# A change to a kernel

A Trainium2 kernel in raw Bass. Each change is traced through the code before it is run; then its result is given, and at the end why.

## The inputs

The reference program's inputs, by name, type and shape:

~~~text
x: float32 [2, 1024, 256]
ctx_768: float32 [2, 77, 192]
L0_attn_W_in: float32 [2064, 256]
L0_attn_b_in: float32 [2064]
L0_attn_in_ln_w: float32 [256]
L0_attn_in_ln_b: float32 [256]
L0_attn_W_out: float32 [256, 512]
L0_attn_out_ln_w: float32 [256]
L0_attn_out_ln_b: float32 [256]
L0_attn_smear_factor: float32 [16]
L0_attn_log_scale: float32 [16]
L0_xattn_Wq: float32 [256, 1024]
L0_xattn_Wk: float32 [192, 1024]
L0_xattn_Wv: float32 [192, 1024]
L0_xattn_Wout: float32 [1024, 256]
L0_xattn_bout: float32 [256]
L0_ffn_gate_w: bfloat16 [32, 256]
L0_ffn_bias: float32 [32]
L0_ffn_W1: bfloat16 [32, 256, 128]
L0_ffn_W3: bfloat16 [32, 256, 128]
L0_ffn_W2: bfloat16 [32, 128, 256]
L0_ffn_sw1: bfloat16 [128, 256]
L0_ffn_sw3: bfloat16 [128, 256]
L0_ffn_sw2: bfloat16 [256, 128]
L1_attn_Wq: float32 [256, 1024]
L1_attn_Wk: float32 [256, 256]
L1_attn_Wv: float32 [256, 256]
L1_attn_Wo: float32 [1024, 256]
L1_xattn_Wq: float32 [256, 256]
L1_xattn_bq: float32 [256]
L1_xattn_Wkv: float32 [512, 192]
L1_xattn_bkv: float32 [512]
L1_xattn_Wo: float32 [256, 256]
L1_xattn_bo: float32 [256]
L1_ffn_Ws1: float32 [256, 128]
L1_ffn_Ws2: float32 [128, 256]
L1_ffn_W1: float32 [8, 256, 128]
L1_ffn_W2: float32 [8, 128, 256]
L1_ffn_Wr: float32 [256, 8]
L2_attn_Wq: float32 [256, 256]
L2_attn_Wk: float32 [256, 256]
L2_attn_Wv: float32 [256, 256]
L2_attn_Wo: float32 [256, 256]
L2_xattn_Wq: float32 [256, 256]
L2_xattn_Wk: float32 [256, 192]
L2_xattn_Wv: float32 [256, 192]
L2_xattn_Wo: float32 [256, 256]
L2_xattn_bo: float32 [256]
L2_ffn_prototypes: float32 [32, 256]
L2_ffn_B: float32 [32, 16, 256]
L2_ffn_A: float32 [32, 256, 16]
L2_ffn_bias: float32 [32, 256]
L2_ffn_temp: float32 []
L3_attn_W_dq: float32 [128, 256]
L3_attn_W_uq: float32 [256, 128]
L3_attn_W_dkv: float32 [128, 256]
L3_attn_W_uk: float32 [256, 128]
L3_attn_W_uv: float32 [256, 128]
L3_attn_W_o: float32 [256, 256]
L3_xattn_g_x: float32 [256]
L3_xattn_b_x: float32 [256]
L3_xattn_g_c: float32 [192]
L3_xattn_b_c: float32 [192]
L3_xattn_Wq: float32 [256, 1024]
L3_xattn_Wk: float32 [192, 1024]
L3_xattn_Wv: float32 [192, 1024]
L3_xattn_Wo: float32 [1024, 256]
L3_ffn_ln_scale: float32 [256]
L3_ffn_ln_bias: float32 [256]
L3_ffn_attn_w: float32 [256, 256]
L3_ffn_attn_b: float32 [256]
L3_ffn_gate_w: float32 [8, 256]
L3_ffn_w1: float32 [8, 256, 1024]
L3_ffn_b1: float32 [8, 1024]
L3_ffn_w2: float32 [8, 1024, 256]
L3_ffn_b2: float32 [8, 256]
L3_ffn_next_w: float32 [256, 256]
L3_ffn_next_b: float32 [256]
~~~

## The kernel

This version passes the check below. Parts that the changes do not touch are left out, as marked.

~~~python
from contextlib import ExitStack, contextmanager
import concourse.bass as bass
from concourse import mybir
F32 = mybir.dt.float32
BF16 = mybir.dt.bfloat16
ALU = mybir.AluOpType
ACT = mybir.ActivationFunctionType
AX = mybir.AxisListType
P = 128
D = 256
DC = D // P
B, T = 2, 1024
N = B * T
NT = N // P
TB = T // P
M = 77
CTX = 192
# ... lines 18 to 33 left out
    def __init__(self, eng, sem, n, turn):
        self.eng, self.sem, self.n, self.turn, self.at = eng, sem, n, turn, 0
# ... lines 36 to 39 left out
    def value(self, at=None):
        return self.turn * self.n + (self.at if at is None else at)
    def wait(self, at=None):
# ... lines 43 to 45 left out
class Phase:
    def __init__(self, k, name):
        self.k, self.name, self.ctx, self.sems, self.s = k, name, ExitStack(), [], {}
    def sb(self, name, shape, dt=F32):
        return self.ctx.enter_context(self.k.nc.sbuf_tensor(f"{self.name}_{name}", shape, dt))
    def sem(self, name):
        s = self.k.nc.alloc_semaphore(f"{self.name}_{name}")
        self.sems.append(s)
        return s
    def sems_of(self, names):
        self.s.update({n: self.sem(n) for n in names.split()})
# ... lines 57 to 66 left out
    def __init__(self, ph, x_in, x_out, xt_out, bias=None, pre=None):
        self.ph, self.x_in, self.x_out, self.xt_out, self.bias, self.pre = ph, x_in, x_out, xt_out, bias, pre
        k = ph.k
        self.y = k.ps[:, 2:4, :].rearrange("p b (t d) -> p (b t) d", d=D)
        self.y_of = lambda g: self.y
        self.own_y = True
        self.by_head = None
        self.tp = k.ps[:, 4:6, :]
        self.xin = ph.sb("xin", [P, GT, D])
        self.r = ph.sb("r", [P, GT, D])
        self.stats = ph.sb("stats", [P, GT, 6])
        self.mv = ph.sb("mv", [P, GT, 2])
        self.ve = ph.sb("ve", [P, GT])
        self.gap = ph.sb("gap", [P, 1])
        self.sd = ph.sb("sd", [P, GT])
        self.rs = ph.sb("rs", [P, GT])
        self.xn = ph.sb("xn", [P, GT, D])
        self.xts = ph.sb("xts", [P, DC, GN])
        ph.sems_of("y_ready xin_ld r_done chain ve_ready sd_ready xn_ready xn_turned xts_ready x_st xt_st")
        self.norms = 2 if pre else 1
        self.n_chain = (self.norms - 1) * (3 * GT + 3) + (bias is not None) + 2 * GT + 1
    def load(self, sp, g):
        ph = self.ph
        after(sp, ph.s["r_done"], g)
        sp.dma_start(self.xin[:], self.x_in[ds(g * GN, GN), :].rearrange("(t p) d -> p t d", p=P)).then_inc(ph.s["xin_ld"], 16)
    def store(self, pool, g):
        ph = self.ph
# ... lines 94 to 102 left out
    def _norm(self, dve, ch, g, n, src, dst, done=None):
        ph = self.ph
# ... lines 105 to 125 left out
        ph = self.ph
# ... lines 127 to 153 left out
        ph = self.ph
# ... lines 155 to 162 left out
        ph = self.ph
# ... lines 164 to 253 left out
    def __init__(self, tiles, scores, mask_at, maxima, exps, turns, values, group, first, last):
        self.tiles, self.scores, self.mask_at, self.maxima, self.exps = tiles, scores, mask_at, maxima, exps
        self.turns, self.values, self.group, self.first, self.last = turns, values, group, first, last
def causal_units(dh):
    per = min(TB, 512 // dh)
    units = []
# ... lines 260 to 270 left out
    units = []
# ... lines 272 to 275 left out
        scores = [(j * step, n_blocks * M, t, kb[0] * M) for j, t in enumerate(tiles)]
        turns = [[(j * step + n * M, M, n * 512 + j * P) for j in range(GT)] for n in range(n_blocks)]
        values = [[(n * 512 + j * P, kb[n]) for n in range(n_blocks)] for j in range(GT)]
        exps = [(j, j * step, j * step + n_blocks * M) for j in range(GT)]
# ... lines 280 to 283 left out
def attention(k, name, units, heads, dk, dh, qt, kt, v_all, o_all, kv_of=1, n_keys=N, key_rows=P):
    nc = k.nc
    cross = units[0].mask_at is None
    HB = min(2, heads)
    turns = heads // HB
    U = len(units)
# ... lines 290 to 293 left out
    before = [sum(len(u.turns) for u in units[:i]) for i in range(U + 1)]
    G = before[-1]
    OG = units[-1].group + 1
    per = units[0].per
    with Phase(k, name) as ph:
        nslot = HB if small else 1
        qs = ph.sb("q", [kd, nslot, kc, N])
        ks = ph.sb("k", [kd, nslot, kc, n_keys])
        vs = ph.sb("v", [key_rows, HB, nblk, dh]) if small else None
        probs = ph.sb("probs", [P, 2, 1024])
        pt = ph.sb("pt", [P, 2, 1024])
        nmax = ph.sb("nmax", [P, 2, GT])
        sums = ph.sb("sums", [P, 2, per])
# ... lines 307 to 310 left out
        S = [k.ps[:, 0:2, :].rearrange("p b c -> p (b c)"), k.ps[:, 2:4, :].rearrange("p b c -> p (b c)")]
        TP = [k.ps[:, 4, :], k.ps[:, 5, :]]
        O = [k.ps[:, 6, :], k.ps[:, 7, :]]
        steps = [(p, u) for p in range(HB) for u in range(U)]
        W = HB * U
        def groups_before(n):
            return (n // U) * G + before[n % U]
        with nc.Block() as block:
# ... lines 319 to 340 left out
                        pool.sem_inc(ph.s["passed"], 1)
                        pool.tensor_copy(vs[:, p, :, :], v_all[0:key_rows, :, ds(kh * dh, dh)]).then_inc(v_ready[p], 1)
            @block.tensor
            def _(pe):
                pe.sem_inc(ph.s["values"], W)
                with times(pe, turns) as t:
                    base = t * W
                    def scores(n):
                        p, i = steps[n]
                        u = units[i]
                        if i == 0:
                            pe.wait_ge(q_ld[p], 16 * t + 16)
                            pe.wait_ge(k_ld[p], 16 * t + 16)
                        pe.wait_ge(ph.s["exps"], base + n + 1)
                        s = S[n % 2]
                        for c0, w, tile, key in u.scores:
                            own = u.mask_at is not None and c0 <= u.mask_at < c0 + w
                            for c in range(kc):
                                ins = pe.matmul(s[:, c0:c0 + w], qs[:, p, c, tile * P:(tile + 1) * P], ks[:, p, c, key:key + w],
                                                start=c == 0, stop=c == kc - 1 and not own)
                            if own:
                                ins = pe.matmul(s[:, u.mask_at:u.mask_at + P], k.ident_b[:], k.mask[:], start=False, stop=True)
                        ins.then_inc(ph.s["scores"], 1)
                    def turn(n):
# ... lines 365 to 368 left out
                        for a, group in enumerate(u.turns):
                            pe.wait_ge(ph.s["moved"], t * (HB * G) + g0 + a + 1)
                            for src, rows, dst in group:
                                at = dst % 512
                                ins = pe.transpose(TP[(g0 + a) % 2][0:rows, at:at + P], probs[:, n % 2, src:src + rows], k.ident[:])
                            ins.then_inc(ph.s["turned"], 1)
                    def values(n):
                        p, i = steps[n]
                        u = units[i]
                        if i == 0 and small:
                            pe.wait_ge(v_ready[p], t + 1)
                        pe.wait_ge(ph.s["moved"], t * (HB * G) + groups_before(n) + len(u.turns) + 2)
                        og = p * OG + u.group
                        if u.first:
                            pe.wait_ge(ph.s["normed"], t * (HB * OG) + og + 1)
                        for j, blocks in enumerate(u.values):
                            o = O[og % 2][:, (u.slot + j) * dh:(u.slot + j + 1) * dh]
                            for a, (src, blk) in enumerate(blocks):
                                v = vs[:, p, blk, :] if small else v_all[0:key_rows, blk, :]
                                ins = pe.matmul(o, pt[0:key_rows, n % 2, src:src + P], v, start=a == 0, stop=a == len(blocks) - 1)
                        ins.then_inc(ph.s["values"], 1)
# ... lines 390 to 399 left out
                act.sem_inc(ph.s["exps"], 2)
# ... lines 401 to 414 left out
            def _(dve):
                dve.sem_inc(ph.s["moved"], 2)
                dve.sem_inc(ph.s["normed"], 2)
                with times(dve, turns) as t:
                    base = t * W
                    def maximum(n):
                        p, i = steps[n]
                        u = units[i]
                        dve.wait_ge(ph.s["scores"], base + n + 1)
                        if cross:
                            w = u.maxima[0][1]
                            src = S[n % 2][:, 0:GT * u.step].rearrange("p (j c) -> p j c", j=GT)[:, :, 0:w]
# ... lines 427 to 430 left out
                    def move(n):
# ... lines 432 to 434 left out
                        dve.wait_ge(ph.s["values"], base + W + max(n - 1, 0))
                        for a, group in enumerate(u.turns):
                            dve.wait_ge(ph.s["turned"], t * (HB * G) + g0 + a + 1)
                            rows = group[0][1]
                            lo, w = group[0][2], len(group) * P
                            dve.tensor_copy(pt[0:rows, n % 2, lo:lo + w], TP[(g0 + a) % 2][0:rows, 0:w]).then_inc(ph.s["moved"], 1)
                    def norm(n):
# ... lines 442 to 446 left out
                        dve.wait_ge(ph.s["exps"], base + n + 3)
                        dve.wait_ge(ph.s["values"], base + W + n + 1)
                        dve.reciprocal(rsum[:, og % 2, :], sums[:, og % 2, :]).then_inc(ph.s["recips"], 1)
                        dve.wait_ge(ph.s["recips"], t * (HB * OG) + og + 1)
                        tile0 = u.tiles[-1] - per + 1
                        src = O[og % 2][:, 0:per * dh].rearrange("p (t d) -> p t d", d=dh)
                        h = t * HB + p
                        dst = o_all[:, tile0:tile0 + per, ds(h * dh, dh)]
                        dve.tensor_tensor(dst, src, rsum[:, og % 2, :, None].to_broadcast([P, per, dh]), ALU.mult).then_inc(ph.s["normed"], 1)
# ... lines 456 to 463 left out
F16 = mybir.dt.float16
class Stack:
    def __init__(self, dh, q_parts, k_parts, rows, max_rows, m0, m_row, m_chunk, q_fill=1.0):
        self.dh, self.q_parts, self.k_parts, self.rows, self.max_rows = dh, q_parts, k_parts, rows, max_rows
        self.m0, self.m_row, self.m_chunk, self.q_fill = m0, m_row, m_chunk, q_fill
STACK_32 = Stack(32, [(0, 0, "h"), (0, 32, "h"), (0, 64, "l")], [(0, 0, "h"), (0, 32, "l"), (0, 64, "h")], [104], 102, 96, 102, 0)
STACK_16 = Stack(16, [(0, 0, "h"), (0, 16, "h"), (0, 32, "l"), (0, 48, "l")], [(0, 0, "h"), (0, 16, "l"), (0, 32, "h"), (0, 48, "l")],
                 [68], 66, 64, 66, 0, q_fill=0.0)
STACK_64 = Stack(64, [(0, 0, "h"), (0, 64, "h"), (1, 0, "l")], [(0, 0, "h"), (0, 64, "l"), (1, 0, "h")], [128, 66], 128, 64, 64, 1)
QC = 512
class Step:
    def __init__(self, turn, batch, q0, heads, firsts, merge, units):
        self.turn, self.batch, self.q0, self.heads = turn, batch, q0, heads
        self.firsts, self.merge, self.units = firsts, merge, units
class First:
    def __init__(self, p, tile, n, step, key, w, chunk, masked):
        self.p, self.tile, self.n, self.step, self.key, self.w, self.chunk, self.masked = p, tile, n, step, key, w, chunk, masked
class Second:
# ... lines 482 to 493 stand in the diff
    for t in range(H // G):
        for b in range(B):
            for c in range(T // QC):
                firsts = [First(p, i, 1, w, d * QC, w, d, d == c)
# ... lines 498 to 504 stand in the diff
    for t in range(H // G):
        for b in range(B):
# ... lines 507 to 513 stand in the diff
    MR = P // G
    own_sums = dh < MR
    C = len(stack.rows)
    R = stack.m_row
    GQ = QC // P
    KR = plan.key_rows
    KH = G if kv_of == 1 else 1
    steps, units = plan.steps, plan.units
# ... lines 522 to 559 stand in the diff
                def load(tb):
                    st = steps[2 * tb]
                    slot = tb % LOADS
                    if tb >= LOADS:
                        sp.wait_ge(s_["b_done"], PR * plan.first_unit[2 * (tb - LOADS) + 2])
                    h0, b = st.heads[0], st.batch
                    sp.sem_inc(s_["loading"], 1)
                    hk = h0 // kv_of
                    for c, r0, part in stack.q_parts:
                        rows = q[part][h0 * dh:(h0 + G) * dh].rearrange("(h d) n -> d h n", d=dh)
                        for g in range(GB):
                            sp.dma_start(qs[r0:r0 + dh, slot, c, g, :, :], rows[:, :, b * T + g * QC:b * T + (g + 1) * QC]).then_inc(ld[slot], 16)
                    for c, r0, part in stack.k_parts:
                        rows = kk[part][hk * dh:(hk + KH) * dh].rearrange("(h d) n -> d h n", d=dh)
                        sp.dma_start(ks[r0:r0 + dh, slot, :, c, :], rows[:, :, b * plan.n_keys:(b + 1) * plan.n_keys]).then_inc(ld[slot], 16)
                    if q_pos is not None:
                        for g in range(GB):
                            rows = q_pos[h0:h0 + G, :, b * T + g * QC:b * T + (g + 1) * QC]
                            sp.dma_start(qs[99:102, slot, 0, g, :, :], rows.rearrange("h r n -> r h n")).then_inc(ld[slot], 16)
# ... lines 579 to 625 stand in the diff
                        for j in range(f.n):
                            col = j * f.step
                            q0 = (f.tile + j) * P
                            ins = pe.matmul(sa[:, col:col + f.w], qs[0:stack.max_rows, slot, 0, st.q0 // QC, f.p, q0:q0 + P],
# ... lines 630 to 702 stand in the diff
                    if n >= SLOTS:
                        act.wait_ge(s_["values"], n - SLOTS + 1)
                    for pr in range(PR):
                        x = n * PR + pr
                        act.wait_ge(s_["b_done"], x + 1)
                        act.activation(probs[:, n % SLOTS, 2 * pr:2 * pr + 2, 0:w], SB[x % 2][:, :, 0:w], ACT.Exp).then_inc(s_["exps"], 1)
                    if u.first and s:
                        evacuate(s - 1)
# ... lines 711 to 762 stand in the diff
        tail_bias = ph.sb("bias", [P, D]) if bias is not None else None
        own = [ph.sb("ln_w", [P, D]), ph.sb("ln_b", [P, D])] if pre else None
        tail = Tail(ph, x_in, x_out, xt_out, tail_bias, own)
        w = ph.sb("w", [P, FC, D])
        ph.sems_of("w_ld")
        n_ld = 16 * (1 + (bias is not None) + 2 * bool(pre))
        Y = [k.ps[:, b:b + 2, :].rearrange("p b (t d) -> p (b t) d", d=D) for b in (2, 6)]
        tail.y_of = lambda g: Y[g % 2]
        with nc.Block() as block:
            @block.sync
            def _(sp):
                sp.dma_start(w[:], weight_rows(wo)).then_inc(ph.s["w_ld"], 16)
                tail.load(sp, 0)
                if bias is not None:
# ... lines 777 to 788 left out
            def _(pe):
                pe.wait_ge(ph.s["w_ld"], n_ld)
# ... lines 791 to 805 left out
            def _(dve):
                dve.wait_ge(ph.s["w_ld"], n_ld)
                for g in range(NG):
                    tail.vector(dve, g)
def turn_out(k, name, o_t, dh, MR, x_in, x_out, xt_out):
    nc = k.nc
    FC = o_t.shape[1]
# ... lines 813 to 848 left out
def project_out(k, name, o_all, F, wo, x_in, x_out, xt_out, bias=None, pre=None, gate=None):
    nc = k.nc
    FC = F // P
    with Phase(k, name) as ph:
# ... lines 853 to 856 left out
        gated = ph.sb("gated", [P, 2, GT, F]) if gate is not None else None
        o_cols = ph.sb("o_cols", [P, 2, FC, GN]) if wo is not None else None
        ph.sems_of("w_ld o_ready o_turned o_moved")
        n_ld = 16 * ((wo is not None) + (bias is not None) + 2 * bool(pre))
        TP = [k.ps[:, 0, :], k.ps[:, 1, :]]
        if wo is not None:
            Y = [k.ps[:, b:b + 2, :].rearrange("p b (t d) -> p (b t) d", d=D) for b in (2, 6)]
# ... lines 864 to 867 left out
        with nc.Block() as block:
# ... lines 869 to 892 left out
            def _(pe):
                for g in range(NG):
                    if wo is not None:
                        if gate is not None:
                            pe.wait_ge(ph.s["o_ready"], g + 1)
                        for c in range(FC):
                            after(pe, ph.s["o_moved"], max(g * FC + c - 1, 0))
                            for t in range(GT):
                                rows = gated[:, g % 2, t, :] if gate is not None else o_all[:, g * GT + t, :]
# ... lines 902 to 1018 left out
def l0_self_attention(k, x_in, x_out, xt_out):
    nc, a = k.nc, k.a
    H, E = 16, 512
    DH = E // H
    EC = E // P
# ... lines 1024 to 1027 left out
    with ExitStack() as keep:
        v_all = keep.enter_context(nc.sbuf_tensor("l0_v_all", [P, NT, E], F32))
        gate = keep.enter_context(nc.sbuf_tensor("l0_gate", [P, EC, N], F32))
        with Phase(k, "l0p") as ph:
            w = ph.sb("w", [P, DC, 4 * E + H])
            bc = ph.sb("bc", [P, 3 * EC])
            by = ph.sb("by", [H, 1])
# ... lines 1035 to 1039 left out
            st = ph.sb("st", [P, 2, T])
# ... lines 1041 to 1043 left out
            ones = ph.sb("ones", [H, T])
            pos = ph.sb("pos", [H, T])
            rest = ph.sb("rest", [H, 2, T])
# ... lines 1047 to 1055 left out
            DONE = 1 + CH + EC + TB
# ... lines 1057 to 1196 left out
        with nc.sbuf_tensor("l0_o_t", [P, EC, N], F32) as o_t:
# ... lines 1198 to 1200 left out
    def __init__(self, parts, kind, scale=1.0, bias=None, dsts=None, n_dst=0, dst=None, needs=0, head=None):
        self.head = head
        self.parts, self.kind, self.scale, self.bias, self.dsts, self.n_dst, self.dst, self.needs = \
            parts, kind, scale, bias, dsts, n_dst, dst, needs
# ... lines 1205 to 1210 left out
def project_in(k, ph, xt, xs, jobs, loads, rope=None, split=False):
    nc = k.nc
    NJ = len(jobs)
    assert NJ % 2 == 0
    st = ph.sb("st", [P, 2, T])
# ... lines 1216 to 1220 left out
    slot = [k.ps[:, 0:2, :].rearrange("p b c -> p (b c)"), k.ps[:, 2:4, :].rearrange("p b c -> p (b c)")]
    stores = [j for j in range(NJ) if jobs[j].kind == "store"]
    keeps = [j for j in range(NJ) if jobs[j].kind == "keep"]
    firsts = [j for j in range(NJ) if jobs[j].kind == "first"]
    rows = [j for j in range(NJ) if jobs[j].kind == "rows"]
    R = len(firsts)
    out_of = [[sum(jobs[i].n_dst for i in range(j) if i % 2 == s and jobs[i].kind == "store") for j in range(NJ + 1)] for s in range(2)]
    with nc.Block() as block:
# ... lines 1229 to 1270 left out
        def _(act):
            act.wait_ge(ph.s["w_ld"], 16 * len(loads))
            with act.Fori(0, B) as b:
                for j, job in enumerate(jobs):
# ... lines 1275 to 1293 left out
                    else:
                        F = job.parts[0][1]
# ... lines 1296 to 1345 left out
def l1_self_attention(k, x_in, x_out, xt_out):
    nc, a = k.nc, k.a
    H, KV, DH = 16, 4, 64
# ... lines 1349 to 1396 left out
        MR = 2 * DH
        v_all = keep.enter_context(nc.sbuf_tensor("l3_v_all", [P, NT, H * MR], F32))
        o_t = keep.enter_context(nc.sbuf_tensor("l3_o_t", [P, H * MR // P, N], F32))
# ... lines 1400 to 1461 left out
        st = ph.sb("st", [P, FC, NM])
# ... lines 1463 to 1468 left out
            rows = ph.sb("rows", [M, B, CTX])
# ... lines 1470 to 1474 left out
        split = isinstance(kt, dict)
# ... lines 1476 to 1577 left out
    stack = None if shared_keys else {16: STACK_16, 64: STACK_64}[DH]
# ... lines 1579 to 1584 left out
        G = 4 if DH <= 32 else 2
# ... lines 1586 to 1665 left out
        before = ph.sb("before", [P, P])
        ones = ph.sb("ones", [P, P])
# ... lines 1668 to 1671 left out
        total, inv = ph.sb("total", [P, NT]), ph.sb("inv", [P, NT])
# ... lines 1673 to 1797 left out
def experts(k, name, E, acc, gates, xt_all, w1, w2, w3=None, half=False):
    nc = k.nc
    I = P
    gated = w3 is not None
# ... lines 1802 to 1814 left out
        Y = [k.ps[:, 4 + 2 * s:6 + 2 * s, :].rearrange("p b (t d) -> p (b t) d", d=D) for s in range(2)]
        xs = [x_parts[:, i] for i in range(2)] if half else [xt_all]
        hs = [h_parts[:, i] for i in range(2)] if half else [hid]
        LEAD = 2
# ... lines 1819 to 1828 left out
                        sp.sem_inc(ph.s["loading"], 1)
# ... lines 1830 to 1918 left out
                    def add(i):
                        s, g = i // NG, i % NG
                        dve.wait_ge(ph.s["y_done"], NG * e + i + 1 + 2 * NG)
                        dve.wait_ge(ph.s["added"], NG * e + max(i + 2 - 1, 0))
                        for j in range(GT):
                            t = g * GT + j
                            ins = dve.scalar_tensor_tensor(out=acc[:, t, :], in0=Y[i % 2][:, j, :], scalar=gates[:, t, ds(e + s, 1)],
                                                           in1=acc[:, t, :], op0=ALU.mult, op1=ALU.add)
                        ins.then_inc(ph.s["added"], 1)
# ... lines 1928 to 1957 left out
        ones = ph.sb("ones", [P, P])
# ... lines 1959 to 1964 left out
        least, total, inv = ph.sb("least", [P, NT]), ph.sb("total", [P, NT]), ph.sb("inv", [P, NT])
# ... lines 1966 to 2049 left out
def l2_feed_forward(k, x_in, x_out, xt_out):
    nc, a = k.nc, k.a
    E, R = 32, 16
    ER = E * R
    RC = ER // P
# ... lines 2055 to 2064 left out
            cols = ph.sb("cols", [P, RC, P])
# ... lines 2066 to 2133 left out
def l3_feed_forward(k, x_in, x_out, xt_out):
    nc, a = k.nc, k.a
    E, HID = 8, 1024
    HC = HID // P
    TW = 2 * P
    norm_columns(k, "f3n", x_in, k.xnt, a["L3_ffn_ln_scale"], a["L3_ffn_ln_bias"])
    with ExitStack() as keep:
        y_all = keep.enter_context(nc.sbuf_tensor("f3_y_all", [P, NT, D], F32))
        with Phase(k, "f3") as ph:
# ... lines 2143 to 2145 left out
            w1, w2 = ph.sb("w1", [P, 2, DC, HID]), ph.sb("w2", [P, 2, HC, D])
# ... lines 2147 to 2154 left out
            with nc.Block() as block:
# ... lines 2156 to 2219 left out
                def _(dve):
                    dve.wait_ge(ph.s["c_ld"], 64)
                    with dve.Fori(0, E // 2) as t:
                        for s in range(2):
# ... lines 2224 to 2232 left out
                            for c in range(DC):
                                dve.tensor_scalar(eo[:, c, :], k.ps[:, 5, c * TW:(c + 1) * TW], b2[:, s, c:c + 1], None, ALU.add).then_inc(ph.s["eo_ready"], 1)
                            dve.wait_ge(ph.s["y_mm"], e + 3)
                            dve.wait_ge(ph.s["y_ready"], e)
                            dve.tensor_tensor(pre[:], k.ps[:, 6, :].rearrange("p (j d) -> p j d", d=D), bnx[:, None, :].to_broadcast([P, 2, D]), ALU.add).then_inc(ph.s["pre_ready"], 1)
        add_and_norm(k, "f3o", y_all, x_in, x_out, xt_out)
class Kernel:
    def __init__(self, nc, a):
        self.nc, self.a = nc, a
        self.ps = nc.alloc_psum_tensor("ps", [P, 8, 512], F32)
        self.ident = nc.alloc_sbuf_tensor("ident", [P, P], F32)
        self.ident_b = nc.alloc_sbuf_tensor("ident_b", [P, P], BF16)
        self.mask = nc.alloc_sbuf_tensor("mask", [P, P], BF16)
        self.mask_t = nc.alloc_sbuf_tensor("mask_t", [P, P], BF16)
        self.x = [self.dram("x0", [N, D]), self.dram("x1", [N, D])]
        self.xt = self.dram("xt", [D, N])
        self.xnt = self.dram("xnt", [D, N])
    def dram(self, name, shape, dt=F32):
        return self.nc.dram_tensor(name, tuple(shape), dt).ap()
def constants(k):
    nc = k.nc
    with Phase(k, "const") as ph:
        ph.sems_of("ld conv")
        idf = ph.sb("idf", [P, 2, P])
        with nc.Block() as block:
            @block.sync
            def _(sp):
                sp.dma_start(k.ident[:], k.a["c_ident"]).then_inc(ph.s["ld"], 16)
# ... lines 2261 to 2264 left out
            def _(dve):
                dve.wait_ge(ph.s["ld"], 48)
                dve.tensor_copy(k.ident_b[:], k.ident[:]).then_inc(ph.s["conv"], 1)
                dve.tensor_copy(k.mask[:], idf[:, 0, :]).then_inc(ph.s["conv"], 1)
                dve.tensor_copy(k.mask_t[:], idf[:, 1, :]).then_inc(ph.s["conv"], 1)
# ... lines 2270 to 2272 left out
def build(nc, a, out, stages):
# ... lines 2274 to 2276 left out
    for n, stage in enumerate(stages):
        last = n == len(stages) - 1
# ... lines 2279 to 2281 left out
def layouts(i):
    import numpy as np
    def cols(v):
        return np.ascontiguousarray(np.reshape(v, (-1, P)).T)
    def rows(v, n=P):
        return np.ascontiguousarray(np.broadcast_to(np.reshape(v, (1, -1)), (n, np.size(v))))
    def by_halves(w):
        return w.reshape(D, -1, 4, 32, 2).transpose(0, 1, 4, 2, 3).reshape(D, -1)
    def kv(w, n):
        return w.reshape((16, 2, 16) + w.shape[1:])[:, n].reshape((256,) + w.shape[1:])
    freq = np.float32(1.0) / np.float32(10000.0) ** (np.arange(0, 64, 2, dtype=np.float32) / np.float32(64))
    angle = np.tile(freq, 4)[:, None] * np.arange(T, dtype=np.float32)[None, :]
    rope = [(f(angle.astype(np.float64)) * 64 ** -0.25).astype(np.float32) for f in (np.cos, np.sin)]
    c = {k: np.asarray(v) for k, v in i.items()}
    r = {
# ... lines 2297 to 2302 stand in the diff
        "L0_attn_W_in": c["L0_attn_W_in"].T,
        "L0_attn_b_col": cols(np.concatenate([c["L0_attn_b_in"][:1024], c["L0_attn_b_in"][1536:2048]])),
        "L0_attn_b_y": c["L0_attn_b_in"][2048:].reshape(16, 1),
        "L0_attn_b_row": rows(c["L0_attn_b_in"][1024:1536]),
        "L0_attn_by_head": np.stack([cols(np.repeat(c["L0_attn_smear_factor"], 32)), cols(np.repeat(c["L0_attn_log_scale"], 32))], 1),
        "L0_attn_W_out": c["L0_attn_W_out"].T,
        "L0_attn_out_ln_w": rows(c["L0_attn_out_ln_w"]),
        "L0_attn_out_ln_b": rows(c["L0_attn_out_ln_b"]),
        "c_before": np.triu(np.ones((P, P), np.float32), 1),
        "L0_ffn_gate_w": c["L0_ffn_gate_w"].T,
        "L0_ffn_bias": rows(c["L0_ffn_bias"]),
        "L0_ffn_W1": np.concatenate([c["L0_ffn_W1"], c["L0_ffn_sw1"].T[None]]),
        "L0_ffn_W3": np.concatenate([c["L0_ffn_W3"], c["L0_ffn_sw3"].T[None]]),
        "L0_ffn_W2": np.concatenate([c["L0_ffn_W2"], c["L0_ffn_sw2"].T[None]]),
        "L1_ffn_W1": np.concatenate([c["L1_ffn_W1"], c["L1_ffn_Ws1"][None]]),
# ... lines 2318 to 2382 left out
~~~

## The check

Each version is built for the chip and then run in the instruction-level simulator with its race detector on. The run must end, and the outputs must be finite and agree with the reference within bounds. A version can fail by a data race, a semaphore race, a deadlock, NaN or inf, wrong values, a read of memory that it has not written, or a refusal by the build. The simulator fills memory that was never written with NaN and refuses most reads of bytes that still belong to an earlier tile.

## Change 1, to the kernel above

~~~diff
--- before.py
+++ after.py
@@ -482,12 +482,45 @@
     def __init__(self, key, vb, off, masked, first, last):
         self.key, self.vb, self.off, self.masked, self.first, self.last = key, vb, off, masked, first, last
 class Plan:
-    def __init__(self, steps, key_rows, n_keys):
+    def __init__(self, steps, key_rows, n_keys, lead, invert_at, spread_at):
         self.steps, self.key_rows, self.n_keys = steps, key_rows, n_keys
+        self.lead, self.invert_at, self.spread_at = lead, invert_at, spread_at
         self.units = [(s, u) for s, st in enumerate(steps) for u in st.units]
         self.first_unit = [sum(len(st.units) for st in steps[:s]) for s in range(len(steps) + 1)]
-        self.first_item = [sum(len(st.firsts) + 1 for st in steps[:s]) for s in range(len(steps) + 1)]
         self.merges = [sum(st.merge for st in steps[:s]) for s in range(len(steps) + 1)]
+    def maxima(self, s):
+        n = len(self.steps[s].firsts)
+        return [("max", s, i) for i in range(n)] + [("turn", s, n)]
+    def lay(self, PR, C, ones):
+        S = len(self.steps)
+        items, beside = [], [[[] for _ in range(PR + 2)] for _ in self.units]
+        def add(what):
+            items.append(what)
+            return len(items) - 1
+        before = [add(it) for s in range(self.lead) for it in self.maxima(s)]
+        for s, st in enumerate(self.steps):
+            todo = self.maxima(s + self.lead) if s + self.lead < S else []
+            cost = [0.15 + st.firsts[0].w / 900 if it[0] == "max" else 0.7 for it in todo]
+            if s >= self.spread_at:
+                at = len(todo) * 2 // 5
+                todo.insert(at, ("spread", s - self.spread_at, 0))
+                cost.insert(at, 0.8)
+            parts = []
+            for n in range(self.first_unit[s], self.first_unit[s + 1]):
+                w = QC - self.units[n][1].off
+                after_ = self.units[n + 1][1] if n + 1 < len(self.units) else None
+                w1 = QC - after_.off if after_ else 0
+                parts += [(n, k, 2 * C * w1) for k in range(PR)] + [(n, PR, 4 * w)] + ([(n, PR + 1, 4 * w)] if ones else [])
+            total, done, spent, all_cost = sum(p[2] for p in parts), 0, 0, sum(cost)
+            for n, k, c in parts:
+                done += c
+                while todo and (spent + cost[0] / 2) * total <= done * all_cost:
+                    spent += cost.pop(0)
+                    beside[n][k].append(add(todo.pop(0)))
+            for it in todo:
+                beside[parts[-1][0]][parts[-1][1]].append(add(it))
+        rest = [add(("spread", s, 0)) for s in range(S - self.spread_at, S)]
+        return items, before, beside, rest
 def causal_plan(H, G):
     gq = QC // P
     steps = []
@@ -498,7 +531,7 @@
                           for d in range(c + 1) for p in range(G) for i in range(gq) for w in [QC if d < c else (i + 1) * P]]
                 units = [Second(j * P, b * TB + j, max(0, j * P - c * QC), j >= c * gq, j == 0, j == (c + 1) * gq - 1) for j in range((c + 1) * gq)]
                 steps.append(Step(t, b, c * QC, range(t * G, (t + 1) * G), firsts, c > 0, units))
-    return Plan(steps, P, T)
+    return Plan(steps, P, T, 2, 1, 2)
 def context_plan(H, G):
     gq = QC // P
     steps = []
@@ -507,7 +540,7 @@
             for c in range(T // QC):
                 firsts = [First(p, 0, gq, P, 0, M, 0, False) for p in range(G)]
                 steps.append(Step(t, b, c * QC, range(t * G, (t + 1) * G), firsts, False, [Second(0, b, 0, False, True, True)]))
-    return Plan(steps, M, M)
+    return Plan(steps, M, M, 4, 2, 4)
 def packed_attention(k, name, plan, G, stack, q, kk, v_all, o_t, kv_of=1, q_pos=None, k_pos=None, gate=None):
     nc = k.nc
     dh = stack.dh
@@ -522,38 +555,43 @@
     S, U = len(steps), len(units)
     PR = G // 2
     GB = T // QC
+    LEAD, INV, SPR = plan.lead, plan.invert_at, plan.spread_at
     SLOTS = 3
-    LOADS = 3
+    LOADS = LEAD // 2 + 2
+    KEEP = SPR + 1
+    RAW = SPR + 2
     TBS = S // 2
+    YC = G * QC // P
     n_ld = len(stack.q_parts) * GB + len(stack.k_parts) + (GB + 1 if q_pos is not None else 0)
-    assert S % 4 == 0
-    beside = [[] for _ in range(U)]
-    for s in range(S - 2):
-        n0, n1 = plan.first_unit[s], plan.first_unit[s + 1]
-        items = len(steps[s + 2].firsts) + 1
-        for i in range(items):
-            beside[n0 + i * (n1 - n0) // items].append((s + 2, i))
-    QR = 4
+    items, before, beside, rest = plan.lay(PR, C, not own_sums)
+    turned_at = {s: a + 1 for a, (what, s, i) in enumerate(items) if what == "turn"}
+    spread_of = {s: a + 1 for a, (what, s, i) in enumerate(items) if what == "spread"}
+    invert_after = [[s for s in range(S) if s + INV < S and plan.first_unit[s + INV + 1] - 1 == n] for n in range(U)]
     with Phase(k, name) as ph:
         qs = ph.sb("qs", [P, LOADS, C, GB, G, QC], F16)
         ks = ph.sb("ks", [P, LOADS, KH, C, plan.n_keys], F16)
         probs = ph.sb("probs", [KR, SLOTS, G, QC])
-        nmax = ph.sb("nmax", [P, 2, 2, G, GQ])
-        mh, ml = ph.sb("mh", [G * GQ, 2, P], F16), ph.sb("ml", [G * GQ, 2, P], F16)
-        o_raw = ph.sb("o_raw", [P, 2, QC])
+        nmax = ph.sb("nmax", [P, LEAD, 2, G, GQ])
+        mh, ml = ph.sb("mh", [G * GQ, LEAD, P], F16), ph.sb("ml", [G * GQ, LEAD, P], F16)
+        o_raw = ph.sb("o_raw", [P, RAW, QC])
         sums = None if own_sums else ph.sb("sums", [P, 2, QC])
-        rinv = ph.sb("rinv", [P, 2, QC])
         ones = None if own_sums else ph.sb("ones", [KR, MR])
-        spread = ph.sb("spread", [P, G, MR]) if own_sums else None
-        ph.sems_of("filled a_done maxed merged split b_done exps values evac spreads recips scaled normed loading passed")
+        y_col, r_col = ph.sb("y_col", [P, KEEP, YC]), ph.sb("r_col", [P, KEEP, YC])
+        r_row = ph.sb("r_row", [G, KEEP, QC])
+        spread = ph.sb("spread", [G, P])
+        ph.sems_of("filled a_done maxed merged split b_done exps values evac recips loading gated c_ld")
         ld = [ph.sem(f"ld{i}") for i in range(LOADS)]
-        m_ld = [ph.sem(f"m_ld{i}") for i in range(2)]
+        m_ld = [ph.sem(f"m_ld{i}") for i in range(LEAD)]
+        y_ld = [ph.sem(f"y_ld{i}") for i in range(KEEP)]
+        r_ld = [ph.sem(f"r_ld{i}") for i in range(KEEP)]
         SA = [k.ps[:, i, :] for i in range(2)]
         SB = [k.ps[0:KR, 2 + 2 * i:4 + 2 * i, :] for i in range(2)]
-        X, Y = k.ps[:, 6, :], k.ps[:, 7, :]
+        X = [k.ps[:, 6, :], k.ps[:, 7, :] if own_sums else k.ps[:, 6, :]]
+        Y = k.ps[:, 7, :]
+        NX = 2 if own_sums else 1
         s_ = ph.s
         EV = 1 if own_sums else 2
-        n_fill = 2 * LOADS + 1
+        n_fill = 2 * LOADS + (0 if own_sums else 1)
         with nc.Block() as block:
             @block.sync
             def _(sp):
@@ -579,47 +617,51 @@
                         sp.dma_start(ks[96:99, slot, :, 0, :], k_pos[h0:h0 + G, :, b * T:(b + 1) * T].rearrange("h r n -> r h n")).then_inc(ld[slot], 16)
                 def maximum_rows(s):
                     st = steps[s]
-                    sp.wait_ge(s_["maxed"], plan.first_item[s + 1])
+                    sp.wait_ge(s_["maxed"], turned_at[s])
                     for i, m in enumerate((mh, ml)):
-                        sp.dma_start(qs[R + i:R + i + 1, (s // 2) % LOADS, stack.m_chunk, st.q0 // QC, :, :], m[:, s % 2, :]).then_inc(m_ld[s % 2], 16)
+                        sp.dma_start(qs[R + i:R + i + 1, (s // 2) % LOADS, stack.m_chunk, st.q0 // QC, :, :], m[:, s % LEAD, :]).then_inc(m_ld[s % LEAD], 16)
                 sp.wait_ge(s_["filled"], n_fill)
+                sp.dma_start(spread[:], k.a["c_spread"][0:G, :] if G == 4 else k.a["c_spread"][4:4 + G, :]).then_inc(s_["c_ld"], 16)
                 for tb in range(min(LOADS, TBS)):
                     load(tb)
                 for s in range(S):
                     maximum_rows(s)
-                    if s % 2 and s >= 3 and (s - 3) // 2 + LOADS < TBS:
-                        load((s - 3) // 2 + LOADS)
+                    tb = (s - LEAD - 1) // 2 + LOADS
+                    if s >= LEAD and s % 2 and tb < TBS:
+                        load(tb)
             @block.gpsimd
             def _(pool):
                 for i in range(LOADS):
                     pool.memset(qs[stack.m0:R + 2, i, stack.m_chunk, :, :, :], stack.q_fill).then_inc(s_["filled"], 1)
                     pool.memset(ks[stack.m0:R + 2, i, :, stack.m_chunk, :], 1.0).then_inc(s_["filled"], 1)
-                pool.wait_ge(s_["filled"], 2 * LOADS)
-                if own_sums:
-                    pool.tensor_copy(spread[:], k.ident[:].rearrange("p (g r) -> p g r", r=MR)[:, :, dh:dh + 1].to_broadcast([P, G, MR])).then_inc(s_["filled"], 1)
-                else:
+                if not own_sums:
+                    pool.wait_ge(s_["filled"], 2 * LOADS)
                     pool.memset(ones[:], 1.0).then_inc(s_["filled"], 1)
                 pool.wait_ge(s_["filled"], n_fill)
-                for s in range(S):
-                    st = steps[s]
-                    b0 = st.batch * T + st.q0
-                    out = o_t[:, st.turn, b0:b0 + QC]
-                    pool.wait_ge(s_["recips"], QR * (s + 1))
-                    last = pool.tensor_tensor(out, o_raw[:, s % 2, :], rinv[:, s % 2, :], ALU.mult)
-                    if gate is not None:
-                        last.then_inc(s_["scaled"], 1)
-                        pool.wait_ge(s_["scaled"], s + 1)
-                        last = pool.tensor_tensor(out, out, gate[:, st.turn, b0:b0 + QC], ALU.mult)
-                    last.then_inc(s_["normed"], 1)
+                for n in range(S + INV - 1):
+                    if n < S:
+                        s, st = n, steps[n]
+                        pool.wait_ge(s_["evac"], EV * (s + 1))
+                        rows = o_raw[dh:P:MR, s % RAW, :] if own_sums else sums[0:P:MR, s % 2, :]
+                        pool.dma_start(y_col[:, s % KEEP, :], rows).then_inc(y_ld[s % KEEP], 16)
+                        if gate is not None:
+                            b0 = st.batch * T + st.q0
+                            raw = o_raw[:, s % RAW, :]
+                            pool.tensor_tensor(raw, raw, gate[:, st.turn, b0:b0 + QC], ALU.mult).then_inc(s_["gated"], 1)
+                    s = n - INV + 1
+                    if s >= 0:
+                        pool.wait_ge(s_["recips"], s + 1)
+                        pool.dma_start(r_row[:, s % KEEP, :], r_col[:, s % KEEP, :]).then_inc(r_ld[s % KEEP], 16)
             @block.tensor
             def _(pe):
-                def first(s, i):
-                    st, a = steps[s], plan.first_item[s] + i
+                def item(a):
+                    what, s, i = items[a]
+                    st = steps[s]
                     slot = (s // 2) % LOADS
                     sa = SA[a % 2]
-                    if i == 0 and s % 2 == 0:
-                        pe.wait_ge(ld[slot], 16 * n_ld * (s // 2 // LOADS + 1))
-                    if i < len(st.firsts):
+                    if what == "max":
+                        if i == 0 and s % 2 == 0:
+                            pe.wait_ge(ld[slot], 16 * n_ld * (s // 2 // LOADS + 1))
                         if a >= 2:
                             pe.wait_ge(s_["maxed"], a - 1)
                         f = st.firsts[i]
@@ -630,73 +672,82 @@
                                             ks[0:stack.max_rows, slot, f.p if KH > 1 else 0, 0, f.key:f.key + f.w], start=True, stop=not f.masked)
                         if f.masked:
                             ins = pe.matmul(sa[:, f.w - P:f.w], k.ident_b[:], k.mask[:], start=False, stop=True)
-                    else:
+                    elif what == "turn":
                         pe.wait_ge(s_["maxed"], a)
                         if st.merge:
                             pe.wait_ge(s_["merged"], plan.merges[s + 1])
-                        ins = pe.transpose(sa[0:G * GQ, 0:P], nmax[:, s % 2, 0, :, :].rearrange("p g t -> p (g t)"), k.ident[:])
+                        ins = pe.transpose(sa[0:G * GQ, 0:P], nmax[:, s % LEAD, 0, :, :].rearrange("p g t -> p (g t)"), k.ident[:])
+                    else:
+                        pe.wait_ge(s_["maxed"], a - 1)
+                        pe.wait_ge(r_ld[s % KEEP], 16 * (s // KEEP + 1))
+                        ins = pe.matmul(sa, spread[:], r_row[:, s % KEEP, :], start=True, stop=True)
                     ins.then_inc(s_["a_done"], 1)
-                def scores(n):
+                def scores(n, pr):
                     s, u = units[n]
                     st = steps[s]
                     slot = (s // 2) % LOADS
-                    if u.first:
-                        pe.wait_ge(m_ld[s % 2], 32 * (s // 2 + 1))
+                    if u.first and pr == 0:
+                        pe.wait_ge(m_ld[s % LEAD], 32 * (s // LEAD + 1))
                     w = QC - u.off
-                    for pr in range(PR):
-                        x = n * PR + pr
-                        if x >= 2:
-                            pe.wait_ge(s_["exps"], x - 1)
-                        for half in range(2):
-                            p = 2 * pr + half
-                            for d, r in enumerate(stack.rows):
-                                ins = pe.matmul(SB[x % 2][:, half, 0:w], ks[0:r, slot, p if KH > 1 else 0, d, u.key:u.key + KR], qs[0:r, slot, d, st.q0 // QC, p, u.off:QC],
-                                                start=d == 0, stop=d == C - 1 and not u.masked)
-                            if u.masked:
-                                ins = pe.matmul(SB[x % 2][:, half, 0:P], k.ident_b[:], k.mask_t[:], start=False, stop=True)
-                        ins.then_inc(s_["b_done"], 1)
+                    x = n * PR + pr
+                    if x >= 2:
+                        pe.wait_ge(s_["exps"], x - 1)
+                    for half in range(2):
+                        p = 2 * pr + half
+                        for d, r in enumerate(stack.rows):
+                            ins = pe.matmul(SB[x % 2][:, half, 0:w], ks[0:r, slot, p if KH > 1 else 0, d, u.key:u.key + KR],
+                                            qs[0:r, slot, d, st.q0 // QC, p, u.off:QC], start=d == 0, stop=d == C - 1 and not u.masked)
+                        if u.masked:
+                            ins = pe.matmul(SB[x % 2][:, half, 0:P], k.ident_b[:], k.mask_t[:], start=False, stop=True)
+                    ins.then_inc(s_["b_done"], 1)
                 def values(n):
                     s, u = units[n]
-                    st = steps[s]
                     w = QC - u.off
                     pe.wait_ge(s_["exps"], PR * (n + 1))
-                    if u.first and s:
-                        pe.wait_ge(s_["evac"], EV * s)
-                    for p, h in enumerate(st.heads):
+                    if u.first and s >= NX:
+                        pe.wait_ge(s_["evac"], EV * (s - NX + 1))
+                    for p, h in enumerate(steps[s].heads):
                         v = v_all[0:KR, u.vb, (h // kv_of) * MR:(h // kv_of + 1) * MR]
-                        ins = pe.matmul(X[p * MR:(p + 1) * MR, u.off:QC], v, probs[:, n % SLOTS, p, 0:w], start=u.first, stop=u.last)
+                        ins = pe.matmul(X[s % 2][p * MR:(p + 1) * MR, u.off:QC], v, probs[:, n % SLOTS, p, 0:w], start=u.first, stop=u.last)
+                    if own_sums:
+                        ins.then_inc(s_["values"], 1)
+                def totals(n):
+                    s, u = units[n]
+                    w = QC - u.off
+                    for p in range(G):
+                        ins = pe.matmul(Y[p * MR:(p + 1) * MR, u.off:QC], ones[:], probs[:, n % SLOTS, p, 0:w], start=u.first, stop=u.last)
+                    ins.then_inc(s_["values"], 1)
+                pe.wait_ge(s_["filled"], n_fill)
+                pe.wait_ge(s_["c_ld"], 16)
+                for a in before:
+                    item(a)
+                for pr in range(PR):
+                    scores(0, pr)
+                for n in range(U):
+                    for pr in range(PR):
+                        if n + 1 < U:
+                            scores(n + 1, pr)
+                        for a in beside[n][pr]:
+                            item(a)
+                    values(n)
+                    for a in beside[n][PR]:
+                        item(a)
                     if not own_sums:
-                        for p in range(G):
-                            ins = pe.matmul(Y[p * MR:(p + 1) * MR, u.off:QC], ones[:], probs[:, n % SLOTS, p, 0:w], start=u.first, stop=u.last)
-                    ins.then_inc(s_["values"], 1)
-                def spread_sums(s):
-                    pe.wait_ge(s_["evac"], s + 1)
-                    if s:
-                        pe.wait_ge(s_["recips"], QR * s)
-                    pe.matmul(Y, spread[:].rearrange("p g r -> p (g r)"), o_raw[:, s % 2, :], start=True, stop=True).then_inc(s_["spreads"], 1)
-                pe.wait_ge(s_["filled"], n_fill)
-                for s in range(2):
-                    for i in range(len(steps[s].firsts) + 1):
-                        first(s, i)
-                scores(0)
-                for n in range(U):
-                    if n + 1 < U:
-                        scores(n + 1)
-                    for s, i in beside[n]:
-                        first(s, i)
-                    values(n)
-                    if own_sums and units[n][1].first and units[n][0]:
-                        spread_sums(units[n][0] - 1)
-                if own_sums:
-                    spread_sums(S - 1)
+                        totals(n)
+                    for a in beside[n][PR + 1]:
+                        item(a)
+                for a in rest:
+                    item(a)
             @block.scalar
             def _(act):
                 def evacuate(s):
                     act.wait_ge(s_["values"], plan.first_unit[s + 1])
-                    if s >= 2:
-                        act.wait_ge(s_["normed"], s - 1)
-                    act.activation(o_raw[:, s % 2, :], X, ACT.Copy).then_inc(s_["evac"], 1)
+                    if s >= RAW:
+                        act.wait_ge(s_["maxed"], spread_of[s - RAW])
+                    act.activation(o_raw[:, s % RAW, :], X[s % 2], ACT.Copy).then_inc(s_["evac"], 1)
                     if not own_sums:
+                        if s >= 2:
+                            act.wait_ge(y_ld[(s - 2) % KEEP], 16 * ((s - 2) // KEEP + 1))
                         act.activation(sums[:, s % 2, :], Y, ACT.Copy).then_inc(s_["evac"], 1)
                 for n, (s, u) in enumerate(units):
                     w = QC - u.off
@@ -711,52 +762,44 @@
                 evacuate(S - 1)
             @block.vector
             def _(dve):
-                def first(s, i):
-                    st, a = steps[s], plan.first_item[s] + i
+                def item(a):
+                    what, s, i = items[a]
+                    st = steps[s]
                     sa = SA[a % 2]
                     dve.wait_ge(s_["a_done"], a + 1)
-                    if i < len(st.firsts):
+                    if what == "max":
                         f = st.firsts[i]
                         src = sa[:, 0:f.w] if f.n == 1 else sa[:, 0:f.n * f.step].rearrange("p (t m) -> p t m", m=f.step)[:, :, 0:f.w]
-                        dve.tensor_reduce(nmax[:, s % 2, f.chunk, f.p, f.tile:f.tile + f.n], src, AX.X, ALU.max, negate=True).then_inc(s_["maxed"], 1)
+                        dve.tensor_reduce(nmax[:, s % LEAD, f.chunk, f.p, f.tile:f.tile + f.n], src, AX.X, ALU.max, negate=True).then_inc(s_["maxed"], 1)
                         if st.merge and i == len(st.firsts) - 1:
                             dve.wait_ge(s_["maxed"], a + 1)
-                            both = [nmax[:, s % 2, c, :, :] for c in range(2)]
+                            both = [nmax[:, s % LEAD, c, :, :] for c in range(2)]
                             dve.tensor_tensor(both[0], both[0], both[1], ALU.min).then_inc(s_["merged"], 1)
+                    elif what == "turn":
+                        if s >= LEAD:
+                            dve.wait_ge(m_ld[s % LEAD], 32 * (s // LEAD))
+                        dve.tensor_copy(mh[:, s % LEAD, :], sa[0:G * GQ, 0:P]).then_inc(s_["split"], 1)
+                        dve.wait_ge(s_["split"], s + 1)
+                        dve.tensor_tensor(ml[:, s % LEAD, :], sa[0:G * GQ, 0:P], mh[:, s % LEAD, :], ALU.subtract).then_inc(s_["maxed"], 1)
                     else:
-                        if s >= 2:
-                            dve.wait_ge(m_ld[s % 2], 32 * (s // 2))
-                        dve.tensor_copy(mh[:, s % 2, :], sa[0:G * GQ, 0:P]).then_inc(s_["split"], 1)
-                        dve.wait_ge(s_["split"], s + 1)
-                        dve.tensor_tensor(ml[:, s % 2, :], sa[0:G * GQ, 0:P], mh[:, s % 2, :], ALU.subtract).then_inc(s_["maxed"], 1)
-                def invert(s, i):
-                    if i == 0:
-                        if own_sums:
-                            dve.wait_ge(s_["spreads"], s + 1)
-                        else:
-                            dve.wait_ge(s_["evac"], EV * (s + 1))
-                        if s >= 2:
-                            dve.wait_ge(s_["normed"], s - 1)
-                    cols = slice(i * P, (i + 1) * P)
-                    src = Y[:, cols] if own_sums else sums[:, s % 2, cols]
-                    dve.reciprocal(rinv[:, s % 2, cols], src).then_inc(s_["recips"], 1)
-                for s in range(2):
-                    for i in range(len(steps[s].firsts) + 1):
-                        first(s, i)
-                left = []
+                        b0 = st.batch * T + st.q0
+                        dve.wait_ge(s_["gated"] if gate is not None else s_["evac"], s + 1 if gate is not None else EV * s + 1)
+                        dve.tensor_tensor(o_t[:, st.turn, b0:b0 + QC], sa, o_raw[:, s % RAW, :], ALU.mult).then_inc(s_["maxed"], 1)
+                def invert(s):
+                    dve.wait_ge(y_ld[s % KEEP], 16 * (s // KEEP + 1))
+                    dve.reciprocal(r_col[:, s % KEEP, :], y_col[:, s % KEEP, :]).then_inc(s_["recips"], 1)
+                for a in before:
+                    item(a)
                 for n in range(U):
-                    for s, i in beside[n]:
-                        first(s, i)
-                        if left:
-                            invert(*left.pop(0))
-                    if units[n][1].first and units[n][0]:
-                        left += [(units[n][0] - 1, i) for i in range(QR)]
-                    if n + 1 == U or units[n + 1][1].first:
-                        for s, i in left:
-                            invert(s, i)
-                        left = []
-                for i in range(QR):
-                    invert(S - 1, i)
+                    for part in beside[n]:
+                        for a in part:
+                            item(a)
+                    for s in invert_after[n]:
+                        invert(s)
+                for s in range(max(S - INV, 0), S):
+                    invert(s)
+                for a in rest:
+                    item(a)
 def project_columns(k, name, o_t, FC, wo, x_in, x_out, xt_out, bias=None, pre=None):
     nc = k.nc
     with Phase(k, name) as ph:
@@ -2297,6 +2340,7 @@
         "c_ident": np.eye(P, dtype=np.float32),
         "c_mask": np.where(np.arange(P)[None, :] > np.arange(P)[:, None], np.float32(-1e30), np.float32(0)),
         "c_mask_t": np.where(np.arange(P)[:, None] > np.arange(P)[None, :], np.float32(-1e30), np.float32(0)),
+        "c_spread": np.concatenate([np.repeat(np.eye(4, dtype=np.float32), 32, 1), np.repeat(np.eye(2, dtype=np.float32), 64, 1)]),
         "x": c["x"].reshape(N, D),
         "L0_attn_in_ln_w": cols(c["L0_attn_in_ln_w"]),
         "L0_attn_in_ln_b": cols(c["L0_attn_in_ln_b"]),
~~~

### Trace

1. Hunks in order.
   - `Plan` gains `lead, invert_at, spread_at`, `maxima` and `lay`. One list `items` orders all users of `SA` (banks 0,1): "max", "turn", "spread".
   - `causal_plan` takes 2,1,2 and `context_plan` 4,2,4.
   - Setup: `LOADS = LEAD//2+2`, `KEEP = SPR+1`, `RAW = SPR+2`; `nmax`, `mh`, `ml` get LEAD slots; new `y_col`, `r_col`, `r_row`, a `[G, P]` `spread`, new semaphores; `X` uses banks 6 and 7 when `own_sums`.
   - SP: `maximum_rows`, the load of `c_spread`, a new reload schedule.
   - Pool: DMA `y_col`, gate multiply in place on `o_raw`, DMA `r_row`.
   - PE: `item`, `scores(n, pr)`, `values`, `totals`.
   - ACT: `evacuate`. DVE: `item`, `invert`.
   - `layouts`: `c_spread` `[6, 128]`.

2. Shapes, taking G=4, MR=32, dh=16 (`own_sums`, since 16 < 32). YC = 4·512/128 = 16. `o_raw[dh:P:MR, slot, :]` picks partitions 16, 48, 80, 112, that is 4×512 elements into `y_col` 128×16: 2048 both sides. `r_row` `[4, 512]` takes them back from `r_col`. Does the element order agree? The two DMAs are inverse flattenings, and the reciprocal is elementwise, so order is restored. With G=2, MR=64: YC = 8, 1024 elements each. `sums[0:P:MR]` takes one row per head, and all MR rows are equal because `ones` is all ones. A partition step of MR in dim 0 of a DMA source: the Trainium skill's one-row-step rule is for compute engines, while its DMA rule says the partition comes from dim 0, which is where this step lies. Whether the builder accepts unequal shapes `[128,16]` and `[4,512]` rests on its checks; the element counts match.

3. `spread`: `c_spread[0:4]` is eye(4) repeated 32 times along columns, `[4,128]`; rows 4 and 5 are eye(2) repeated 64 times. The matmul `pe.matmul(sa, spread[:], r_row[...])` contracts 4 partitions and gives out[p, q] = r_row[p//MR, q], 512 columns of fp32, one bank. Correct for G=4 and G=2. Operands are both F32 and both start at partition 0. `k.a["c_spread"]` comes from `layouts`; how `a` is declared lies in left-out lines, and the other constants enter by the same dictionary. PE waits `c_ld` 16 before any item, so `spread` is written first.

4. `SA` reuse. "max" at a waits `maxed >= a-1`, meaning item a-2 is consumed. "turn" waits a, "spread" a-1. A spread at a<2 cannot occur, since `before` holds many items. Does each item raise `maxed` exactly once on DVE? max: one; turn: one, by `ml`; spread: one. `merged` is separate. PE and DVE walk the same lists in the same order: before, then beside[n][k] for ascending k, then rest. DVE waits `a_done >= a+1`. In PE order, `beside[n][PR]` follows values(n) and `[PR+1]` follows totals. Does `lay` add in the same order? `parts` are (n,0..PR-1), (n,PR), (n,PR+1), and `add` numbers as it appends. The order agrees. With no `ones`, nothing lands at PR+1.

5. Does `lay` ever pop an empty `cost` or fail on total 0? At the last unit, n+1 = U gives w1 = 0, but values cost 4w > 0. In the loop `cost[0]` is read only when `todo` is non-empty. When the last steps have an empty `todo`, `at` = 0, the insert works. Does `items` need "turn" of s before maximum rows of s are used? Turn of s lands beside step s-LEAD, and step s's scores for its first unit are issued at unit n-1 of step s-1. For LEAD=2 that is a full step later.

6. Deadlock over spreads. Causal: spread s-2 is put beside step s. DVE at that item waits `gated` >= s-1, or without a gate `evac` >= EV*(s-2)+1. PE waits `r_ld` of s-2. Chain: evacuate(s-2) is issued by ACT at the first unit of step s-1, after that unit's exps. Pool then DMAs `y_col`; DVE `invert(s-2)` occurs at `invert_after[n]` with n = first_unit[s'+INV+1]-1, s'=s-2, INV=1: first_unit[s]-1, the last unit of step s-1. It precedes step s's items on DVE. Pool's turn for `r_row` of s-2: n - INV + 1 = n, so the same trip n = s-2. Pool waits `recips >= s-1`, supplied by that invert. The order closes. Does DVE's invert at the end of step s-1 block something ACT or PE needs for evac(s-2)? It needs values of step s-2 and exps of unit first_unit[s-1], requiring PE only through unit first_unit[s-1]-1 and the scores of unit first_unit[s-1]. PE before that point runs items up to and including that step's predecessor, all handled by DVE before. PE continues beside[] items of step s-1 without needing the invert, being two ahead in `SA` at most and the DVE serving them first. Closed.

7. Context: SPR=4, INV=2, LEAD=4, one unit per step. invert(s) follows unit s+2. Pool trip n handles `y_col` of n then `r_row` of n-1. Trip n waits evac(n), then recips n; recips for n-1 comes after DVE unit n+1. Spread s-4 sits beside step s; it needs `r_row` s-4, which comes on Pool trip s-3, needing evac(s-3) and invert(s-4) after unit s-2. Both precede step s: evac(s-3) happens at unit s-2 on ACT. Does invert(s) wait on something late? invert(s) after unit s+2 needs `y_ld` of s: Pool trip s, after trip s-1's `recips >= s-1`, which is invert(s-2), after unit s. Closed. Tail: `max(S-INV,0)..S` inverts the last two; `s + INV < S` leaves exactly those. Pool runs to n = S+INV-2, s = S-1. Closed.

8. Slot reuse. `o_raw`: evacuate(s) waits `maxed >= spread_of[s-RAW]`. Causal RAW=4: evacuate(s) runs at step s+1; spread s-4 lies beside step s-2. Context RAW=6: spread s-6 beside step s-2. `maxed` spread item follows in DVE order, so the reader of `o_raw` is done, and it waited for the gate. Without a gate, was Pool's DMA of `o_raw` rows finished? The spread depends on `r_ld`, hence recips, hence `y_ld`: landed.
   But the gate: Pool's DMA reads rows `dh:P:MR` of `o_raw[:, s % RAW]`, then `pool.tensor_tensor(raw, raw, gate[...])` writes all 128 partitions of the same slot, those rows included. Is there a wait between? The lines are `pool.dma_start(y_col[...], rows).then_inc(y_ld...)`, then directly the multiply with only `evac` waited before both. Nothing waits on `y_ld` on Pool. The DMA runs on the SDMA engines after Pool issues it, and the Trainium skill says the ordering available is the completion semaphore. So the write races with the read, provided a gated call has `own_sums` true.

9. Which call is gated? In `l0_self_attention`, H=16, E=512, DH=32, and `gate` is `[P, EC, N]`, EC = 4, matching `gate[:, st.turn, ...]` and `o_t` `[P, EC, N]`. FC = 4 with G=4 gives MR = 32 = dh. Then `own_sums = dh < MR` is False, so `rows` is `sums[0:P:MR]`, not `o_raw`. The DMA and multiply touch different buffers. The suspicion closes for layer 0; the l3 call has `v_all` width H·MR with MR = 2·DH and no gate is visible there, and no other gate of this layout is printed.

10. `sums` path: `sums[:, s%2]` rewritten at s waits `y_ld` of s-2. Y and X single: `values` waits evac EV·(s-NX+1) = 2s, so both evacuated, before either. `values` with `ones` increments only in totals; ACT waits on it before rewriting probs. With `not own_sums`, evac wait for DVE is `EV*s+1`; sums' copy on ACT follows in order, so 2s+1 means o_raw done. Fine. Banks: X 6, Y 7 separate.
   Concurrent users of banks 6/7 with `own_sums`: X[1] at bank 7 has no Y user left. Good.

11. `y_col`/`r_col`/`r_row` at KEEP=3 (causal). `y_col` slot s rewritten by Pool DMA at trip s; its reader invert(s-3) raised `recips` s-2, waited by Pool at trip s-3. `r_col` slot: invert(s) rewrites; r_row DMA of s-3 must have read. invert(s) waits `y_ld` s only; Pool issued r_row DMA s-3 earlier, but completion? DVE's spread item for s-3 waits `a_done`, after PE's `r_ld` wait, and precedes invert(s) on DVE: spread s-3 is beside step s-1, invert(s) after step s+1. Closed. `r_row` slot s rewritten after `recips >= s+1`, which follows that spread on DVE, whose `a_done` shows PE finished. Context KEEP=5: spread s-5 beside s-1, invert(s) after s+2. Closed.
   `y_ld` as a semaphore: at most one DMA in flight per slot.

12. `m_ld[s%LEAD]` counts 32 per use; the next use follows DVE's wait `32*(s//LEAD)`. `nmax` slot s%LEAD: DVE's max for s overwrites after turn s-LEAD, whose `a_done` it awaited. `qs` reload: causal LOADS=3, load after odd s≥3, tb=(s-3)//2+3, unchanged. Context LOADS=4: s=5, tb=4; load(4) waits `b_done` >= PR·first_unit[2], the scores of steps 0 and 1. Slot 0 is read by scores of steps 0,1 and max items of 0,1; SP waited for the turn of 5. Needed before max of step 8, beside step 4. `maximum_rows(6)` behind it is beside step 2; load waits PR·2 only. If S=8 total, TBS=4 and none reload. Closed.

13. Space: the change removes `rinv` (4 KiB) and one old `spread`; adds o_raw 4 KiB (RAW 4 against 2) and small columns, `r_row` 6 KiB, `spread` 512 bytes; context adds a slot to `qs`, `ks`, and o_raw 8 KiB, `r_row` 10 KiB. The total cannot be formed, as `v_all` residents differ by call. Layer 0 causal: qs 3·2·4·512·2 = 24 KiB, ks 3·4·1024·2 = 24 KiB, probs 24, o_raw 8, sums 4, r_row 6, others about 2, with v_all 32, gate 32, o_t 32: about 188 KiB, under 208 before the small residents.

14. Weighing. The riskiest access is Pool's in-place gate on `o_raw` beside the DMA; it closes for the printed gated layer because `rows` comes from `sums`. Slot counts, orders and `SA` turns close. Remaining doubt is the builder's view of the reshaping DMA. The forecast is a pass.

Verdict before the run: it passes the check (chance of passing: 69 in 100).

### Result

The version passed the check. It also gave the right result on a Trainium2 chip.

## Why change 1 passed

A near version failed with a semaphore race:

~~~text
SemaphoreRace: SP (I-902) increments semaphore 110:l0a_loading from 17 to 18 and is not ordered after PE (I-1141)'s wait for it >= 17, which can be met by SP (I-888) (incremented it to 16) and also by SP (I-888) (incremented it to 16) and this update: on hardware the wait may pass after either.
~~~

From that version to this one:

~~~diff
--- before.py
+++ after.py
@@ -580,5 +580,5 @@
         r_row = ph.sb("r_row", [G, KEEP, QC])
         spread = ph.sb("spread", [G, P])
-        ph.sems_of("filled a_done maxed merged split b_done exps values evac recips loading gated")
+        ph.sems_of("filled a_done maxed merged split b_done exps values evac recips loading gated c_ld")
         ld = [ph.sem(f"ld{i}") for i in range(LOADS)]
         m_ld = [ph.sem(f"m_ld{i}") for i in range(LEAD)]
@@ -622,5 +622,5 @@
                         sp.dma_start(qs[R + i:R + i + 1, (s // 2) % LOADS, stack.m_chunk, st.q0 // QC, :, :], m[:, s % LEAD, :]).then_inc(m_ld[s % LEAD], 16)
                 sp.wait_ge(s_["filled"], n_fill)
-                sp.dma_start(spread[:], k.a["c_spread"][0:G, :] if G == 4 else k.a["c_spread"][4:4 + G, :]).then_inc(s_["loading"], 16)
+                sp.dma_start(spread[:], k.a["c_spread"][0:G, :] if G == 4 else k.a["c_spread"][4:4 + G, :]).then_inc(s_["c_ld"], 16)
                 for tb in range(min(LOADS, TBS)):
                     load(tb)
@@ -719,5 +719,5 @@
                     ins.then_inc(s_["values"], 1)
                 pe.wait_ge(s_["filled"], n_fill)
-                pe.wait_ge(s_["loading"], 17)
+                pe.wait_ge(s_["c_ld"], 16)
                 for a in before:
                     item(a)
~~~

The place that could most easily have broken is the order between the SP load of `spread` and PE's first use of it. It holds because `c_ld` has one increment, the 16 on that DMA, and PE runs `pe.wait_ge(s_["c_ld"], 16)` before any item.

The near version put those 16 on `loading`, which each `load(tb)` also raises with `sp.sem_inc(s_["loading"], 1)`, and PE waited for 17. The message names it: I-902 raises `110:l0a_loading` from 17 to 18 with no order against PE's wait for >= 17, which can be met with I-888's increment or with I-902's as well. PE therefore cannot tell which sources made up the 17.

The deciding rule, that an increment the wait did not count, if it can stand in for part of what the wait counted, must be ordered after the wait or after the increments that the wait counted, is the one the message applies.

The Trainium skill adds why a chip could suffer: the 16 of a DMA issued from SP or ACT arrive in pieces, 16 − k at once. By its rule for k, the four-row load in l0 gives k = 4, so 12 arrive early. Three initial loads add 3, making 15, so 17 could be reached with two of four engines landed. That outcome is inferred from these rules and was not run on a chip; the near version was stopped by the simulator.

The trace in hindsight. Step 3 decided it with "PE waits `c_ld` 16 before any item"; it did not ask what else raises `c_ld`, though the printed code shows no other source. Step 14 ranked Pool's in-place gate as riskiest instead; step 9's closing, `own_sums` False for dh = 32 and MR = 32, recounts correctly. Steps 3 and 9 rest partly on left-out lines: how `a` is declared, and the calls that pass G and the gate. The pass settles that the build takes the `[4, 512]` to `[128, 16]` DMA and finds `c_spread`, and that the SBUF total fits.

To carry over. When a change adds a DMA load that another engine waits for, list every increment of the semaphore it signals; if plain increments that the wait does not count share it, ordered neither after the wait nor after the increments it counts, the wait's count does not show that the load has landed.
